# A change to a kernel

A Trainium2 kernel in raw Bass. Each change is traced through the code before it is run; then its result is given, and at the end why.

## The inputs

From the reference program:

~~~python
kernel_name = 'mk_xattn_ffn_d1_seqx_r8_1d90e1'
~~~

The reference program's inputs, by name, type and shape:

~~~text
x: float32 [4, 256, 256]
ctx_512: float32 [4, 256, 64]
mask_SxS2_bk1: bool [256, 256]
mask_BxS2_bf0: bool [4, 256]
L0_xattn_Wq: float32 [64, 64]
L0_xattn_bq: float32 [64]
L0_xattn_Wk: float32 [64, 64]
L0_xattn_bk: float32 [64]
L0_ffn_Wr: float32 [64, 256]
L0_ffn_router_bias: float32 [64]
L0_ffn_affinity: float32 [64, 4]
L0_ffn_te_W1: float32 [128, 256]
L0_ffn_te_b1: float32 [128]
L0_ffn_te_W2: float32 [4, 128]
L0_ffn_te_b2: float32 [4]
L0_ffn_Wg: float32 [64, 256, 64]
L0_ffn_Wu: float32 [64, 256, 64]
L0_ffn_Wd: float32 [64, 64, 256]
L0_ffn_Sg: float32 [2, 256, 256]
L0_ffn_Su: float32 [2, 256, 256]
L0_ffn_Sd: float32 [2, 256, 256]
~~~

## The kernel

This version passes the check below. Parts that the changes do not touch are left out, as marked.

~~~python
from contextlib import ExitStack
import concourse.bass as bass
from concourse import mybir
F32 = mybir.dt.float32
F16 = mybir.dt.float16
BF16 = mybir.dt.bfloat16
I32 = mybir.dt.int32
U32 = mybir.dt.uint32
U8 = mybir.dt.uint8
ALU = mybir.AluOpType
ACT = mybir.ActivationFunctionType
AX = mybir.AxisListType
P = 128
B, S, D = 4, 256, 256
H = 64
E, F, K, ND = 64, 64, 4, 4
NSH, HSH = 2, 256
N = B * S
NT = N // P
TPB = S // P
# ... lines 21 to 28 stand in the diff
BIG = 1e30
# ... lines 30 to 47 stand in the diff
        def sb(name, shape, dt=F32):
# ... lines 49 to 56 stand in the diff
        proj_sb = sb("proj_sb", [P, N + 2 * H + 2])
        router_sb = sb("router_sb", [P, DC * E + DC * P + ND + 1])
        wr_sb = router_sb[:, 0:DC * E].rearrange("p (c e) -> p c e", c=DC)
        te1_sb = router_sb[:, DC * E:DC * (E + P)].rearrange("p (c j) -> p c j", c=DC)
        te2_sb = router_sb[:, DC * (E + P):DC * (E + P) + ND]
        b1_sb = router_sb[:, DC * (E + P) + ND:]
# ... lines 63 to 70 left out
        hsh = sb("hsh", [P, NSH * DC, N])
# ... lines 72 to 75 left out
        sc = sb("sc", [P, 2, TPB, S])
        kneg = z[:, 0:B, :].rearrange("p b t -> p (b t)")
        aneg = z[:, B:B + TPB, :]
        xg = sb("xg", [P, XB, D])
        xgT = sb("xgT", [P, 2, DC, P])
        sg = sb("sg", [P, 2, F])
# ... lines 82 to 95 stand in the diff
        mv1 = sb("mv1", [P, NT, 2])
        mv2 = sb("mv2", [P, NT, 2])
# ... lines 98 to 121 left out
        need = sb("need", [E, 2, P])
        need_bf = sb("need_bf", [E, P], BF16)
        code8 = sb("code8", [P, NT, 8])
# ... lines 125 to 144 stand in the diff
        junk = z[:, 0, :].rearrange("p (n e) -> p n e", e=E)
        zden = sb("zden", [P, 3, NT])
        wgt = sb("wgt", [P, NJ])
        pb = [ctx.enter_context(nc.psum_tensor(f"pb{i}", [P, 512], F32)) for i in range(8)]
# ... lines 149 to 156 stand in the diff
        stat1, mv1_ok, var1, rstd1_ok, nmr1_ok, qc_ok = sem("stat1"), sem("mv1_ok"), sem("var1"), sem("rstd1_ok"), sem("nmr1_ok"), sem("qc_ok")
        score_ps, score_x, score_m, nmax_ok, exp_ok = (sem("score_ps"), sem("score_x"), sem("score_m"), sem("nmax_ok"), sem("exp_ok"))
        keep_ok, rinv_ok, x1_ok = sem("keep_ok"), sem("rinv_ok"), sem("x1_ok")
        stat2, mv2_ok, var2, rstd2_ok, nmr2_ok, z_ok = (
            sem("stat2"), sem("mv2_ok"), sem("var2"), sem("rstd2_ok"), sem("nmr2_ok"), sem("z_ok"))
        z_out = sem("z_out")
        zT_ps, zT_sb = sem("zT_ps"), sem("zT_sb")
        h1_ps, h1_ok, tl_ps, task_dve, task_exp, td_ps, tdT_ok = (
            sem("h1_ps"), sem("h1_ok"), sem("tl_ps"), sem("task_dve"), sem("task_exp"), sem("td_ps"), sem("tdT_ok"))
        logit_ps, lb_ok, top_ok, cut_ok, marked_ok, chosen_ok = (
# ... lines 167 to 175 stand in the diff
        xT_ps, xT_sb, tok_set, gu_ps, silu_ok, h_ok, hT_ps, hT_sb, y_ps, y_sb = (
            sem("xT_ps"), sem("xT_sb"), sem("tok_set"), sem("gu_ps"), sem("silu_ok"), sem("h_ok"), sem("hT_ps"),
            sem("hT_sb"), sem("y_ps"), sem("y_sb"))
        zeroed = sem("zeroed")
        y_out = [sem(f"y_out{n}") for n in range(YB)]
        back = [sem(f"back{n}") for n in range(NC)]
        pick_ok, w_step = sem("pick_ok"), sem("w_step")
        down_ps, mixed, shared_in, out_ok = sem("down_ps"), sem("mixed"), sem("shared_in"), sem("out_ok")
        def x_rows(dram, b):
            return dram[b * S:(b + 1) * S, :].rearrange("(c p) d -> p c d", p=P)
        def turn_count(eng):
# ... lines 187 to 193 stand in the diff
            def head(s):
                def which(lag):
                    if s < lag:
                        return None
                    q = s - lag
                    return (True, q, q % U, q - q % U) if q < NP else (False, q - NP, q % U, q - q % U - NP)
                return which
            for s in range(NP + HEAD * U):
                step(head(s), s % U, s - s % U - NP, s)
            n_turns, end = counts()
            with eng.Fori(HEAD, n_turns) as turn:
                for k in range(U):
                    step(lambda lag: (False, turn * U + (k - lag), (k - lag) % U, turn * U + (k - lag - (k - lag) % U)), k, turn * U, None)
            for k in range(lags - 1):
                step(lambda lag: (False, end + (k - lag), (k - lag) % U, end + (k - lag - (k - lag) % U)) if k < lag else None, k, end, None)
            return end
        @block.sync
        def _(sp):
# ... lines 212 to 214 left out
            sp.dma_start(amask_sb[:, :, :], amask.rearrange("(c p) t -> p c t", p=P)).then_inc(ld_mask, 16)
            for b in range(1, B):
                sp.dma_start(xs[:, TPB * b:TPB * (b + 1), :], x_rows(x, b)).then_inc(ld_x[b], 16)
            sp.dma_start(router_sb[:, :], router).then_inc(ld_router, 16)
            sp.dma_start(aff_sb[:, :], task).then_inc(ld_task, 16)
            sp.dma_start(b2_sb[:, :], b2.partition_broadcast(B)).then_inc(ld_b2, 16)
# ... lines 221 to 247 stand in the diff
                sp.dma_start(out[i * P:(i + 1) * P, :], xs[:, i, :]).then_inc(out_ok, 16)
            sp.wait_ge(out_ok, 16 * NT)
        @block.gpsimd
        def _(pool):
            g = nc.gpsimd
            g.memset(mhalf[:, :], -0.5).then_inc(const_ok, 1)
            g.memset(warm[:, :], 0.0).then_inc(warm_ok, 1)
# ... lines 255 to 268 stand in the diff
            def add_masks(b):
                if b == 0:
                    pool.wait_ge(aneg_ok, 1)
                    pool.wait_ge(mask_ok, 1)
                g.tensor_tensor(mb[:, :, b, :], aneg, kneg[:, b * S:(b + 1) * S].unsqueeze(1).broadcast_to([P, TPB, S]),
                                ALU.add).then_inc(mask_ok, 1)
            for b in range(B):
                t = slice(TPB * b, TPB * (b + 1))
                pool.wait_ge(var1, b + 1)
                g.tensor_tensor(rstd1[:, t], veps[:, 0, t], mhalf[:, t], ALU.pow).then_inc(rstd1_ok, 1)
# ... lines 279 to 285 stand in the diff
                t = slice(TPB * b, TPB * (b + 1))
                g.tensor_tensor(rstd2[:, t], veps[:, 1, t], mhalf[:, t], ALU.pow).then_inc(rstd2_ok, 1)
            pool.wait_ge(lmax_ok, 1)
            g.tensor_tensor(logit[:, :, :], logit[:, :, :], lmax[:, :].unsqueeze(2).broadcast_to([P, NT, E]),
# ... lines 290 to 310 left out
            n_turns = turn_count(pool)
# ... lines 312 to 330 left out
        def _(act):
# ... lines 332 to 373 left out
            def unit(n):
                act.wait_ge(unit_ps, n + 1)
                if n >= 2:
                    act.wait_ge(unit_h, n - 1)
                bank = 2 * (n % 2)
# ... lines 379 to 396 stand in the diff
                tile = which(1)
                if tile:
                    pair, q, m, r = tile
                    n = m % 2
                    act.wait_ge(gu_ps, q + 1 if pair else q + (NP + 1))
                    if not pair or q >= 2:
                        act.wait_ge(h_ok, q - 1 if pair else q + (NP - 1))
                    a.activation(sg[:, n, :], pb[2 + n][:, 0:F], ACT.Silu).then_inc(silu_ok, 1)
                tile = which(2)
                if tile:
                    pair, q, m, r = tile
                    n = m % 2
                    at = q if pair else q + NP
                    act.wait_ge(hT_ps, at + 1)
                    if not pair or q >= 2:
                        act.wait_ge(y_ps, at - 1)
                    a.activation(hT[:, n, :], pb[7][:, 0:P], ACT.Identity).then_inc(hT_sb, 1)
                tile = which(3)
                if tile:
                    pair, q, m, r = tile
                    n = m % YB
                    act.wait_ge(y_ps, q + 1 if pair else q + (NP + 1))
                    if pair and q >= YB:
                        act.wait_ge(y_out[n], 16 * (q // YB))
# ... lines 421 to 428 stand in the diff
        @block.vector
# ... lines 430 to 438 stand in the diff
                for i in range(TPB * b, TPB * (b + 1)):
                    v.bn_stats(st[:, i, :], xs[:, i, :]).then_inc(stat1, 1)
# ... lines 441 to 549 left out
            def codes():
                dve.wait_ge(rank_ps, 1)
                v.tensor_tensor(slotmap[:, :, :], pb[7][:, :].rearrange("p (i e) -> p i e", e=E), chosen[:, :, :], ALU.mult).then_inc(code_ok, 1)
                dve.wait_ge(code_ok, 1)
                for i in range(NT):
                    v.max(code8[:, i, :], slotmap[:, i, :]).then_inc(code8_ok, 1)
# ... lines 556 to 585 stand in the diff
                v.tensor_scalar(code_i[:, 3, :], code_i[:, 0, :], STEP - 1, None, ALU.bitwise_and).then_inc(code_step, 1)
                v.tensor_scalar(code_i[:, 4, :], code_i[:, 0, :], 10, None, ALU.logical_shift_right).then_inc(code_step, 1)
                dve.wait_ge(slot_ok, 1)
                for i in range(NT):
                    v.max(slot8[:, i, :], slotmap[:, i, :]).then_inc(slot8_ok, 1)
                dve.wait_ge(code_step, 6)
# ... lines 592 to 597 left out
                dve.wait_ge(code_step, 9)
                v.tensor_tensor(slot_f[:, 3, :], slot_f[:, 0, :], slot_f[:, 5, :], ALU.add).then_inc(slotf, 1)
                dve.wait_ge(slotf, 1)
                v.tensor_tensor(slot_f[:, 2, :], slot_f[:, 2, :], slot_f[:, 0, :], ALU.subtract).then_inc(slotf, 1)
                dve.wait_ge(slotf, 3)
                v.tensor_tensor(slot_f[:, 4, :], slot_f[:, 2, :], slot_f[:, 1, :], ALU.mult).then_inc(slotf, 1)
# ... lines 604 to 618 stand in the diff
                v.tensor_scalar(turns[:, 0:1], turns_f[:, :], float(HEAD + 1), None, ALU.max).then_inc(turns_step, 1)
# ... lines 620 to 642 stand in the diff
                i, k = j // K, j % K
                if j >= 4:
                    dve.wait_ge(pick_ok, j - 3)
                v.scalar_tensor_tensor(junk[:, j % 4, :], slotmap[:, i, :], slot8[:, i, k:k + 1], logit[:, i, :],
                                       ALU.is_equal, ALU.mult, accum_out=pick[:, j:j + 1]).then_inc(pick_ok, 1)
# ... lines 648 to 658 left out
            def unit(n):
                i, hc, blk = units[n]
                dve.wait_ge(unit_sb, 2 * n + 2 if n < EARLY else EARLY + n + 1)
                u = sgu_v[:, 1, n % 2, :] if n < EARLY else pb[2 * (n % 2) + 1][:, :]
                v.tensor_tensor(hsh[:, 2 * i + hc, blk * 512:(blk + 1) * 512], sgu_v[:, 0, n % 2, :], u,
                                ALU.mult).then_inc(unit_h, 1)
            for n in range(EARLY):
                unit(n)
            def step(which, k, first, s):
                tile = which(0)
                if tile:
                    pair, q, m, r = tile
                    n = m % 2
                    at = q if pair else q + NP
# ... lines 673 to 675 left out
                    v.tensor_copy(xgT[:, n, :, :], pb[n][:, 0:D].rearrange("p (c n) -> p c n", c=DC)).then_inc(xT_sb, 1)
                    if not pair:
                        v.tensor_copy(tok_now[:, m:m + 1], tok_over[:, bass.ds(q + XB, 1)]).then_inc(tok_set, 1)
                tile = which(1)
                if tile:
                    pair, q, m, r = tile
# ... lines 682 to 712 stand in the diff
                if 13 <= s < 29:
                    pick_choice(2 * (s - 13))
                    pick_choice(2 * (s - 13) + 1)
                if s == 29:
                    weights_of_choices()
            over_tiles(dve, step, 4, lambda: (turn_count(dve), last_turn_end(dve)))
            def add_choice(j):
                i, k = j // K, j % K
                dve.wait_ge(back[j % NC], 16 * (j // NC + 1))
                if k:
                    dve.wait_ge(mixed, j)
                if j == NJ - 1:
                    dve.wait_ge(shared_in, NT)
                v.scalar_tensor_tensor(xs[:, i, :], z[:, j % NC, :], wgt[:, j:j + 1], xs[:, i, :],
                                       ALU.mult, ALU.add).then_inc(mixed, 1)
# ... lines 728 to 746 left out
        def _(pe):
# ... lines 748 to 752 left out
            for b in range(B):
                pe.wait_ge(qk_sb, 2 * (b // 2 + 1))
                for c in range(TPB):
                    q0 = b * S + c * P
                    ins = t.matmul(pb[4 + b][:, c * S:(c + 1) * S], qkT[0:H, 0, q0:q0 + P], qkT[0:H, 1, b * S:(b + 1) * S],
# ... lines 758 to 771 left out
            def unit(n, g, halves=(0, 1)):
                i, hc, blk = units[n]
                if n == 0 and g == 0 and 0 in halves:
                    pe.wait_ge(ld_shared, 16)
                if 2 <= n < EARLY + 2:
                    pe.wait_ge(unit_sb, 2 * (n - 1))
                elif n >= EARLY + 2:
                    pe.wait_ge(unit_h, n - 1)
                for h in halves:
                    ins = t.matmul(pb[2 * (n % 2) + g][:, :], sgu_sb[:, i, g, h, hc * P:(hc + 1) * P],
                                   zT[:, h, blk * 512:(blk + 1) * 512], start=(h == 0), stop=(h == DC - 1),
                                   skip_group_check=True)
                if g and 1 in halves:
                    ins.then_inc(unit_ps, 1)
            for b in range(B):
                pe.wait_ge(z_ok, TPB * (b + 1))
                for h in range(DC):
                    for c in range(TPB):
                        i = TPB * b + c
                        ins = t.transpose(pb[b][:, h * S + c * P:h * S + (c + 1) * P], z[:, i, h::DC], ident[:, :])
# ... lines 792 to 796 left out
            for h in range(DC):
                ins = t.matmul(pb[5][:, 0:B], te1_sb[:, h, :], zsum[:, h, :], start=(h == 0), stop=(h == DC - 1))
# ... lines 799 to 807 left out
            for b in range(B):
                ins = t.matmul(pb[LG_BANK[b // 2]][:, b % 2 * TPB * E:(b % 2 + 1) * TPB * E].rearrange("p (i e) -> p i e", e=E),
# ... lines 810 to 821 left out
            for i in range(NT - 1):
                ins = t.matmul(pb[7][:, (i + 1) * E:].rearrange("p (i e) -> p i e", e=E), ones_bf[:, :],
                               chosen[:, i, :].unsqueeze(1).broadcast_to([P, NT - 1 - i, E]),
                               start=False, stop=(i == NT - 2), skip_group_check=True)
            ins.then_inc(rank_ps, 1)
            pe.wait_ge(logit_sb, 2)
            for i in range(NT):
                ins = t.matmul(pb[5][0:E, 0:P], chosen[:, i, :], ones_bf[:, :], start=(i == 0), stop=(i == NT - 1))
# ... lines 830 to 845 stand in the diff
                     start=False, stop=True, skip_group_check=True).then_inc(base_ps, 1)
            t.matmul(pb[5][0:E, 256:257], tri[0:E, 0:E], need_bf[:, 0:1], start=True, stop=True, skip_group_check=True)
# ... lines 848 to 855 stand in the diff
                if tile:
                    pair, q, m, r = tile
                    n = m % 2
                    at = q if pair else q + NP
                    pe.wait_ge(got[m], 16 * (q // XB + 1) if pair else r * (16 // XB) + (NP // XB + 1) * 16)
                    if not pair or q >= 2:
                        pe.wait_ge(xT_sb, at - 1)
# ... lines 863 to 881 stand in the diff
                    at = q if pair else q + NP
# ... lines 883 to 908 stand in the diff
                    n = m % 2
                    at = q if pair else q + NP
# ... lines 911 to 947 stand in the diff
            pe.wait_ge(y_sb, end + NP)
            def shared_out(i):
                if i >= 4:
                    pe.wait_ge(shared_in, i - 3)
                for q in range(NSH * DC):
                    ins = t.matmul(pb[4 + i % 4][:, 0:D], hsh[:, q, i * P:(i + 1) * P], sd_sb[:, q, :],
# ... lines 954 to 962 left out
def kernel(x, ctx_512, mask_SxS2_bk1, mask_BxS2_bf0, L0_xattn_Wq, L0_xattn_bq, L0_xattn_Wk, L0_xattn_bk,
# ... lines 964 to 972 left out
    arrays = {
# ... lines 974 to 976 left out
        "amask": mask_SxS2_bk1,
        "kmask": mask_BxS2_bf0.reshape(B * S),
        "router": np.concatenate([by_feature(L0_ffn_Wr.T).reshape(P, -1), by_feature(L0_ffn_te_W1.T).reshape(P, -1),
                                  L0_ffn_te_W2.T, L0_ffn_te_b1[:, None]], 1),
        "task": L0_ffn_affinity.T,
# ... lines 982 to 989 stand in the diff
    aps = {k: nc.dram_tensor(f"in_{k}", v.shape, mybir.dt.from_np(v.dtype), kind="ExternalInput").ap() for k, v in arrays.items()}
    out = nc.dram_tensor("out", (N, D), F32, kind="ExternalOutput").ap()
    build_xattn_moe(nc, *aps.values(), out)
    r = run_bass_kernel_spmd(nc, [{f"in_{k}": v for k, v in arrays.items()}], core_ids=[0])
    return r.results[0]["out"].reshape(B, S, D)
~~~

## The check

Each version is built for the chip and then run in the instruction-level simulator with its race detector on. The run must end, and the outputs must be finite and agree with the reference within bounds. A version can fail by a data race, a semaphore race, a deadlock, NaN or inf, wrong values, a read of memory that it has not written, or a refusal by the build. The simulator fills memory that was never written with NaN and refuses most reads of bytes that still belong to an earlier tile.

## Change 1, to the kernel above

~~~diff
--- before.py
+++ after.py
@@ -21,8 +21,10 @@
 DC = D // P
 HB = P // 2
 NP = E // 2
-MAXOV = 64
+MAXG = 64
+MAXOV = MAXG // 2
 SLOTS = (NP + MAXOV) * P
+WE = DC * 2 * F + D // 2
 STEP = N
 NJ = NT * K
 GJ = 2 * K
@@ -30,18 +32,17 @@
 SENTINEL = -3e38
 CHOSEN = 3e38
 ROUND = 12582912.0
-SKIP = 5001.0
 EPS = 1e-5
 U = 4
-HEAD = 2
 XB = 4
 YB = 4
-GU_LAG, D_LAG = 1, 3
+WB = 4
+NC = 8
+EARLY = 2
+NR = NJ // GJ
 LG_BANK = (4, 6)
-NC = 8
-EARLY = 3
-NR = NJ // GJ
-def build_xattn_moe(nc, x, proj, amask, kmask, router, task, b2, rbias, shared, wgu, wd, out):
+HEAD = 1
+def build_xattn_moe(nc, x, proj, amask, kmask, router, task, b2, rbias, shared, weights, out):
     z_dram = nc.dram_tensor("z_rows", (N, D), F32, kind="Internal").ap()
     y_dram = nc.dram_tensor("y_slots", (SLOTS, D), I32, kind="Internal").ap()
     with ExitStack() as ctx:
@@ -49,8 +50,8 @@
             return ctx.enter_context(nc.sbuf_tensor(name, shape, dt))
         def sem(name):
             return ctx.enter_context(nc.semaphore(name))
-        wgu_sb = sb("wgu_sb", [P, E, DC, 2 * F])
-        wd_sb = sb("wd_sb", [P, E // 2, D])
+        w_sb = sb("w_sb", [P, E, WE])
+        w_over = sb("w_over", [P, WB, 2, WE])
         shared_sb = sb("shared_sb", [P, NSH * 2 * DC * HSH + NSH * DC * D])
         sgu_sb = shared_sb[:, 0:NSH * 2 * DC * HSH].rearrange("p (i g c h) -> p i g c h", i=NSH, g=2, c=DC)
         sd_sb = shared_sb[:, NSH * 2 * DC * HSH:].rearrange("p (q d) -> p q d", d=D)
@@ -82,14 +83,13 @@
         hh = sb("hh", [P, 2, 2, F])
         hT = sb("hT", [P, 2, P])
         ysb = sb("ysb", [P, YB, D])
-        hh2 = sb("hh2", [P, 2, P])
         tok_now = sb("tok_now", [P, XB], U32)
         ident = sb("ident", [P, P])
         ones_bf = sb("ones_bf", [P, P], BF16)
         tri = sb("tri", [P, P], BF16)
         tri_less = sb("tri_less", [E, E], BF16)
         lanes = sb("lanes", [P, P, GJ], F16)
-        pair_lanes = sb("pair_lanes", [P, P, GJ], F16)
+        expert_keys = sb("expert_keys", [P, E, GJ], F16)
         e_step = sb("e_step", [1, E], BF16)
         tok_no = sb("tok_no", [P, NT])
         st = sb("st", [P, NT, 6])
@@ -125,20 +125,17 @@
         code_i = sb("code_i", [P, 5, NJ], I32)
         slot8 = sb("slot8", [P, NT, 8])
         slot_f = sb("slot_f", [P, 6, NJ])
-        slot_i = sb("slot_i", [P, 3, NJ], I32)
+        slot_i = sb("slot_i", [P, 2, NJ], I32)
         slot_h = sb("slot_h", [P, 2, NJ], F16)
-        oh_lane = (sc[:, :, :, :].rearrange("p a c s -> p (a c s)").bitcast(F16)
-                   .rearrange("p (n l j) -> p n l j", n=2, j=GJ))
-        oh_tile = sb("oh_tile", [P, 2, MAXOV, GJ], F16)
-        oh_val = sb("oh_val", [P, 2, MAXOV, GJ], F16)
-        empty = sb("empty", [P, MAXOV])
+        lane_no = (sc[:, :, :, :].rearrange("p a c s -> p (a c s)").bitcast(F16)
+                   .rearrange("p (n l j) -> p n l j", n=NR, j=GJ))
+        one_hots = hsh[:, 2, :].bitcast(F16).rearrange("p (w n l j) -> p w n l j", w=2, n=2, j=GJ)
+        oh_lane, oh_group = one_hots[:, 0], one_hots[:, 1]
         tok = sb("tok", [P, NP], U32)
         tok_over = sb("tok_over", [P, MAXOV + XB], U32)
         cuml = sb("cuml", [E, 1])
-        cmp = sb("cmp", [E, MAXOV], BF16)
-        tile_e = sb("tile_e", [P, 2, MAXOV], I32)
-        gu_at = sb("gu_at", [1, MAXOV + 2 * U], I32)
-        parity = sb("parity", [P, 2, MAXOV])
+        cmp = sb("cmp", [E, MAXG], BF16)
+        group_e = sb("group_e", [1, MAXG + 2 * WB], I32)
         turns_f = sb("turns_f", [1, 1])
         turns = sb("turns", [1, 2], I32)
         pick = sb("pick", [P, NJ])
@@ -149,8 +146,8 @@
         ld_proj, ld_mask, ld_router = sem("ld_proj"), sem("ld_mask"), sem("ld_router")
         ld_task, ld_b2, ld_rb, ld_shared, ld_kmask = sem("ld_task"), sem("ld_b2"), sem("ld_rb"), sem("ld_shared"), sem("ld_kmask")
         ld_x = [sem(f"ld_x{b}") for b in range(B)]
-        ld_gu = [sem(f"ld_gu{n}") for n in range(8)]
-        ld_d = [sem(f"ld_d{n}") for n in range(4)]
+        ld_w = [sem(f"ld_w{n}") for n in range(8)]
+        ld_over = [sem(f"ld_over{n}") for n in range(WB)]
         step_ok = sem("step_ok")
         const_ok, warm_ok, aneg_ok, mask_ok = sem("const_ok"), sem("warm_ok"), sem("aneg_ok"), sem("mask_ok")
         proj_ps, qk_sb = sem("proj_ps"), sem("qk_sb")
@@ -167,9 +164,9 @@
             sem("logit_ps"), sem("lb_ok"), sem("top_ok"), sem("cut_ok"), sem("marked_ok"), sem("chosen_ok"))
         rank_ps, code_ok, code8_ok, code_step = sem("rank_ps"), sem("code_ok"), sem("code8_ok"), sem("code_step")
         count_ps, need_ok, base_ps, slot_ok = sem("count_ps"), sem("need_ok"), sem("base_ps"), sem("slot_ok")
-        slot8_ok, slotf, onehot, valued, listed, tok_step = (
-            sem("slot8_ok"), sem("slotf"), sem("onehot"), sem("valued"), sem("listed"), sem("tok_step"))
-        cmp_ok, turns_step, expert_ps, expert_step, at_ok = sem("cmp_ok"), sem("turns_step"), sem("expert_ps"), sem("expert_step"), sem("at_ok")
+        slot8_ok, slotf, lane_ok, group_ok, valued, listed, tok_step = (
+            sem("slot8_ok"), sem("slotf"), sem("lane_ok"), sem("group_ok"), sem("valued"), sem("listed"), sem("tok_step"))
+        cmp_ok, turns_step, expert_ps, expert_ok = sem("cmp_ok"), sem("turns_step"), sem("expert_ps"), sem("expert_ok")
         logit_sb, lmax_ok, lsub_ok, lexp_ok = sem("logit_sb"), sem("lmax_ok"), sem("lsub_ok"), sem("lexp_ok")
         unit_ps, unit_sb, unit_h = sem("unit_ps"), sem("unit_sb"), sem("unit_h")
         got = [sem(f"got{n}") for n in range(XB)]
@@ -187,7 +184,7 @@
             eng.wait_ge(turns_step, 4)
             return eng.value_load(turns[0:1, 0:1], min_val=HEAD + 1, max_val=MAXOV // U)
         def last_turn_end(eng):
-            return eng.value_load(turns[0:1, 1:2], min_val=U, max_val=MAXOV - 2 * U) + 2 * U
+            return eng.value_load(turns[0:1, 1:2], min_val=0, max_val=MAXOV - 2 * U) + 2 * U
         units = [(0, 0, 0), (0, 0, 1), (0, 1, 0), (1, 0, 0), (1, 1, 0), (0, 1, 1), (1, 0, 1), (1, 1, 1)]
         block = ctx.enter_context(nc.Block())
         def over_tiles(eng, step, lags, counts):
@@ -221,27 +218,38 @@
             sp.dma_start(rb_sb[:, :], rbias.partition_broadcast(P)).then_inc(ld_rb, 16)
             sp.dma_start(shared_sb[:, :], shared).then_inc(ld_shared, 16)
             def load_weights(n):
-                sp.dma_start(wgu_sb[:, 8 * n:8 * (n + 1), :, :].rearrange("p e c f -> p e (c f)"),
-                             wgu[8 * n:8 * (n + 1), :, :].rearrange("e p n -> p e n")).then_inc(ld_gu[n], 16)
-                if n % 2 == 0:
-                    q = 4 * n
-                    sp.dma_start(wd_sb[:, q:q + 8, :],
-                                 wd[2 * q:2 * q + 16, :, :].rearrange("(q a) f d -> (a f) q d", a=2)).then_inc(ld_d[n // 2], 16)
+                sp.dma_start(w_sb[:, 8 * n:8 * (n + 1), :],
+                             weights[8 * n:8 * (n + 1), :, :].rearrange("e p n -> p e n")).then_inc(ld_w[n], 16)
             for n in range(4):
                 load_weights(n)
             for b in range(B):
                 sp.wait_ge(z_ok, TPB * (b + 1))
                 sp.dma_start(x_rows(z_dram, b), z[:, TPB * b:TPB * (b + 1), :]).then_inc(z_out, 16)
                 load_weights(4 + b)
+            def load_over(group, n):
+                _, experts = nc.values_load_multi_w_load_instructions(
+                    group_e[0:1, bass.ds(group, 2)], engines=[mybir.EngineType.SP], min_val=0, max_val=E - 1,
+                    skip_runtime_bounds_check_because="VectorE has bounded the expert of every group by E - 1")
+                for g, e in enumerate(experts):
+                    sp.dma_start(w_over[:, n, g, :], weights[bass.ds(e, 1), :, :].rearrange("o p n -> p (o n)")).then_inc(ld_over[n], 16)
             for t in range(NP):
                 sp.wait_ge(y_sb, t + 1)
                 sp.dma_start(y_dram[t * P:(t + 1) * P, :], ysb[:, t % YB, :].bitcast(I32)).then_inc(y_out[t % YB], 16)
+                if t in (16, 19, 22, 25):
+                    if t == 16:
+                        sp.wait_ge(expert_ok, 2)
+                    load_over((t - 16) // 3 * 2, (t - 16) // 3)
             n_turns = turn_count(sp)
-            with sp.Fori(0, n_turns) as turn:
+            def store(turn, k):
+                sp.wait_ge(y_sb, turn * U + (NP + k + 1))
+                sp.dma_start(y_dram[bass.ds((turn * U + (NP + k)) * P, P), :],
+                             ysb[:, k % YB, :].bitcast(I32)).then_inc(y_out[k % YB], 16)
+            with sp.Fori(0, n_turns - 1) as turn:
                 for k in range(U):
-                    sp.wait_ge(y_sb, turn * U + (NP + k + 1))
-                    sp.dma_start(y_dram[bass.ds((turn * U + (NP + k)) * P, P), :],
-                                 ysb[:, k % YB, :].bitcast(I32)).then_inc(y_out[k % YB], 16)
+                    store(turn, k)
+                    load_over(turn * (2 * U) + 2 * (k + WB), k % WB)
+            for k in range(U):
+                store(n_turns - 1, k)
             for i in range(NT):
                 sp.wait_ge(mixed, (i + 1) * K)
                 sp.wait_ge(shared_in, i + 1)
@@ -255,14 +263,14 @@
             g.memset(ident[:, :], 0.0).then_inc(const_ok, 1)
             g.memset(ones_bf[:, :], 1.0).then_inc(const_ok, 1)
             g.iota(lanes[:, :, :], [[1, P], [0, GJ]], base=0, channel_multiplier=0, allow_small_or_imprecise_dtypes=True).then_inc(const_ok, 1)
-            g.iota(tok_no[:, :], [[P, NT]], base=1, channel_multiplier=1, allow_small_or_imprecise_dtypes=True).then_inc(const_ok, 1)
+            g.iota(tok_no[:, :], [[P, NT]], base=-N, channel_multiplier=1, allow_small_or_imprecise_dtypes=True).then_inc(const_ok, 1)
             g.iota(e_step[:, :], [[STEP, E]], base=0, channel_multiplier=0, allow_small_or_imprecise_dtypes=True).then_inc(step_ok, 1)
             pool.wait_ge(const_ok, 3)
             g.affine_select(out=ident[:, :], in_=ident[:, :], compare_op=ALU.not_equal, fill=1.0, base=0,
                             pattern=[[-1, P]], channel_multiplier=1).then_inc(const_ok, 1)
             g.affine_select(out=tri[:, :], in_=ones_bf[:, :], compare_op=ALU.is_ge, fill=0.0, base=0,
                             pattern=[[1, P]], channel_multiplier=-1).then_inc(const_ok, 1)
-            g.memset(tri_less[:, :], float(P)).then_inc(const_ok, 1)
+            g.memset(tri_less[:, :], float(HB)).then_inc(const_ok, 1)
             pool.wait_ge(const_ok, 8)
             g.affine_select(out=tri_less[:, :], in_=tri_less[:, :], compare_op=ALU.is_gt, fill=0.0, base=0,
                             pattern=[[1, E]], channel_multiplier=-1).then_inc(const_ok, 1)
@@ -279,7 +287,7 @@
                 if b >= 1:
                     add_masks(b - 1)
             add_masks(B - 1)
-            g.iota(pair_lanes[:, :, :], [[STEP, 2], [1, HB], [0, GJ]], base=0, channel_multiplier=0,
+            g.iota(expert_keys[:, :, :], [[STEP // HB, E], [0, GJ]], base=0, channel_multiplier=0,
                    allow_small_or_imprecise_dtypes=True).then_inc(step_ok, 1)
             for b in range(B):
                 pool.wait_ge(var2, b + 1)
@@ -379,18 +387,15 @@
                 a.activation(sgu_v[:, 0, n % 2, :], pb[bank][:, :], ACT.Silu).then_inc(unit_sb, 1)
                 if n < EARLY:
                     a.activation(sgu_v[:, 1, n % 2, :], pb[bank + 1][:, :], ACT.Identity).then_inc(unit_sb, 1)
-            def value(r, tiles, base):
-                n = r % 2
-                act.wait_ge(onehot, 2 * (base + r) + 1)
-                if base + r >= 2:
-                    act.wait_ge(listed, base + r - 1)
+            def value(r):
+                act.wait_ge(lane_ok, r + 1)
                 for c in range(GJ // K):
                     i = r * GJ // K + c
-                    a.activation(oh_val[:, n, 0:tiles, c * K:(c + 1) * K], oh_tile[:, n, 0:tiles, c * K:(c + 1) * K], ACT.Identity,
+                    a.activation(lane_no[:, r, :, c * K:(c + 1) * K], oh_lane[:, r % 2, :, c * K:(c + 1) * K], ACT.Identity,
                                  scale=tok_no[:, i:i + 1]).then_inc(valued, 1)
             unit(0)
             for r in range(NR):
-                value(r, NP, 0)
+                value(r)
             for n in range(1, EARLY):
                 unit(n)
             def step(which, k, first, s):
@@ -421,8 +426,6 @@
                     elif not pair:
                         act.wait_ge(y_out[n], r * (16 // YB) + 16 * NP // YB)
                     a.activation(ysb[:, n, :], pb[4 + m % 2][:, 0:D], ACT.Identity).then_inc(y_sb, 1)
-                if s in (2, 4, 6, 8):
-                    value((s - 2) // 2, MAXOV, NR)
             over_tiles(act, step, 4, lambda: (turn_count(act), last_turn_end(act)))
             for n in range(EARLY, len(units)):
                 unit(n)
@@ -430,9 +433,8 @@
         def _(dve):
             v = nc.vector
             v.memset(xg[:, :, :], 0.0).then_inc(zeroed, 1)
-            v.memset(gu_at[:, :], 0).then_inc(at_ok, 1)
+            v.memset(group_e[:, :], 0).then_inc(expert_ok, 1)
             v.memset(tok_over[:, MAXOV:], 0).then_inc(tok_step, 1)
-            v.memset(hh2[:, :, :], 0.0).then_inc(zeroed, 1)
             def stats(b):
                 t = slice(TPB * b, TPB * (b + 1))
                 dve.wait_ge(ld_x[b], 16)
@@ -556,30 +558,34 @@
                 dve.wait_ge(code8_ok, NT)
                 v.tensor_scalar(code_i[:, 0, :].rearrange("p (i k) -> p i k", k=K), code8[:, :, 0:K], -1.0, None, ALU.add).then_inc(code_step, 1)
                 dve.wait_ge(code_step, 1)
-                v.tensor_scalar(code_i[:, 1, :], code_i[:, 0, :], 2 * STEP - 1, None, ALU.bitwise_and).then_inc(code_step, 1)
-                v.tensor_scalar(code_i[:, 2, :], code_i[:, 0, :], 11, None, ALU.logical_shift_right).then_inc(code_step, 1)
+                v.tensor_scalar(code_i[:, 1, :], code_i[:, 0, :], HB - 1, None, ALU.bitwise_and).then_inc(code_step, 1)
+                v.tensor_scalar(code_i[:, 2, :], code_i[:, 0, :], 6, None, ALU.logical_shift_right).then_inc(code_step, 1)
                 dve.wait_ge(code_step, 3)
                 v.tensor_copy(slot_h[:, :, :], code_i[:, 1:3, :]).then_inc(code_step, 1)
                 dve.wait_ge(code_step, 4)
-            def one_hot(r, tiles, lane_no, base, tile_0):
+            def one_hot_lanes(r):
+                n, cols = r % 2, slice(r * GJ, (r + 1) * GJ)
+                if r >= 2:
+                    dve.wait_ge(valued, 2 * (r - 1))
+                v.tensor_tensor(oh_lane[:, n, :, :], lanes[:, 0:HB, :],
+                                slot_h[:, 0, cols].unsqueeze(1).broadcast_to([P, HB, GJ]), ALU.is_equal).then_inc(lane_ok, 1)
+            def one_hot_groups(r, keys, base):
                 n, cols = r % 2, slice(r * GJ, (r + 1) * GJ)
                 if base + r >= 2:
                     dve.wait_ge(listed, base + r - 1)
-                    dve.wait_ge(valued, 2 * (base + r - 1))
-                v.tensor_tensor(oh_tile[:, n, 0:tiles, :], lanes[:, tile_0:tile_0 + tiles, :],
-                                slot_h[:, 1, cols].unsqueeze(1).broadcast_to([P, tiles, GJ]), ALU.is_equal).then_inc(onehot, 1)
-                v.tensor_tensor(oh_lane[:, n, :, :], lane_no[:, :, :],
-                                slot_h[:, 0, cols].unsqueeze(1).broadcast_to([P, P, GJ]), ALU.is_equal).then_inc(onehot, 1)
-            def tokens(dst, src, tiles, rounds, step):
+                v.tensor_tensor(oh_group[:, n, :, :], keys,
+                                slot_h[:, 1, cols].unsqueeze(1).broadcast_to([P, MAXG, GJ]), ALU.is_equal).then_inc(group_ok, 1)
+            def tokens(dst, src, rounds):
                 dve.wait_ge(listed, rounds)
-                v.tensor_scalar(empty[:, 0:tiles], src, 0.0, SKIP, ALU.is_equal, ALU.mult).then_inc(tok_step, 1)
-                dve.wait_ge(tok_step, step + 1)
-                v.scalar_tensor_tensor(dst, src, -1.0, empty[:, 0:tiles], ALU.add, ALU.add).then_inc(tok_step, 1)
+                for g in range(2):
+                    v.tensor_scalar(dst[g * HB:(g + 1) * HB, :], src[:, g::2], float(N), None, ALU.add).then_inc(tok_step, 1)
             def needs():
                 dve.wait_ge(count_ps, 1)
-                v.tensor_scalar(need[:, 0, :], pb[5][0:E, 0:P], 1.0 / P, 0.5 - (0.5 + HB) / P, ALU.mult, ALU.add).then_inc(need_ok, 1)
+                v.tensor_scalar(need[:, 0, :], pb[5][0:E, 0:P], float(HB), 1.0 / HB, ALU.max, ALU.mult).then_inc(need_ok, 1)
                 dve.wait_ge(need_ok, 1)
-                v.tensor_scalar(need_bf[:, :], need[:, 0, :], ROUND, -ROUND, ALU.add, ALU.add).then_inc(need_ok, 1)
+                v.tensor_scalar(need[:, 1, :], need[:, 0, :], -0.5 - 0.5 / HB, ROUND, ALU.add, ALU.add).then_inc(need_ok, 1)
+                dve.wait_ge(need_ok, 2)
+                v.tensor_scalar(need_bf[:, :], need[:, 1, :], -ROUND, None, ALU.add).then_inc(need_ok, 1)
             def slots():
                 dve.wait_ge(base_ps, 1)
                 v.tensor_tensor(slotmap[:, :, :], pb[7][:, :].rearrange("p (i e) -> p i e", e=E), chosen[:, :, :], ALU.mult).then_inc(slot_ok, 1)
@@ -604,15 +610,14 @@
                 dve.wait_ge(slotf, 4)
                 v.tensor_tensor(slot_i[:, 0, :], slot_f[:, 3, :], slot_f[:, 4, :], ALU.add).then_inc(slotf, 1)
                 dve.wait_ge(slotf, 5)
-                v.tensor_scalar(slot_i[:, 1, :], slot_i[:, 0, :], P - 1, None, ALU.bitwise_and).then_inc(slotf, 1)
-                v.tensor_scalar(slot_i[:, 2, :], slot_i[:, 0, :], 7, None, ALU.logical_shift_right).then_inc(slotf, 1)
+                v.tensor_scalar(slot_i[:, 1, :], slot_i[:, 0, :], 6, None, ALU.logical_shift_right).then_inc(slotf, 1)
+                dve.wait_ge(slotf, 6)
+                v.tensor_copy(slot_h[:, 1, :], slot_i[:, 1, :]).then_inc(slotf, 1)
                 dve.wait_ge(slotf, 7)
-                v.tensor_copy(slot_h[:, :, :], slot_i[:, 1:3, :]).then_inc(slotf, 1)
-                dve.wait_ge(slotf, 8)
             def turn_numbers():
                 dve.wait_ge(base_ps, 2)
                 v.tensor_copy(cuml[:, :], pb[5][0:E, 256:257]).then_inc(cmp_ok, 1)
-                v.tensor_scalar(turns_f[:, :], pb[5][0:1, 260:261], 1.0 / U, 0.5 - 0.5 / U, ALU.mult, ALU.add).then_inc(turns_step, 1)
+                v.tensor_scalar(turns_f[:, :], pb[5][0:1, 260:261], 0.5 / U, 0.5 - 0.25 / U, ALU.mult, ALU.add).then_inc(turns_step, 1)
                 dve.wait_ge(turns_step, 1)
                 v.tensor_scalar(turns_f[:, :], turns_f[:, :], ROUND, -ROUND, ALU.add, ALU.add).then_inc(turns_step, 1)
                 dve.wait_ge(turns_step, 2)
@@ -620,23 +625,17 @@
                 dve.wait_ge(turns_step, 3)
                 v.tensor_scalar(turns[:, 1:2], turns[:, 0:1], -2.0, float(U), ALU.add, ALU.mult).then_inc(turns_step, 1)
                 dve.wait_ge(cmp_ok, 1)
-                v.tensor_scalar(cmp[:, :], lanes[0:E, 0:MAXOV, 0], cuml[:, :], None, ALU.is_ge).then_inc(cmp_ok, 1)
-            def tile_experts():
+                v.tensor_scalar(cmp[:, :], lanes[0:E, 0:MAXG, 0], cuml[:, :], None, ALU.is_ge).then_inc(cmp_ok, 1)
+            def group_experts():
                 dve.wait_ge(expert_ps, 1)
-                v.tensor_scalar(tile_e[:, 0, :], pb[6][:, 320:320 + MAXOV], float(E - 1), None, ALU.min).then_inc(expert_step, 1)
-                dve.wait_ge(expert_step, 1)
-                dve.wait_ge(at_ok, 1)
-                v.tensor_copy(gu_at[:, GU_LAG:GU_LAG + MAXOV], tile_e[0:1, 0, :]).then_inc(at_ok, 1)
-                v.tensor_scalar(tile_e[:, 1, :], tile_e[:, 0, :], 1, None, ALU.bitwise_and).then_inc(expert_step, 1)
-                dve.wait_ge(expert_step, 2)
-                v.tensor_copy(parity[:, 1, :], tile_e[:, 1, :]).then_inc(expert_step, 1)
-                v.tensor_scalar(parity[:, 0, :], tile_e[:, 1, :], -1.0, 1.0, ALU.mult, ALU.add).then_inc(expert_step, 1)
-                dve.wait_ge(expert_step, 4)
+                dve.wait_ge(expert_ok, 1)
+                v.tensor_scalar(group_e[:, 0:MAXG], pb[6][0:1, 320:320 + MAXG], float(E - 1), None, ALU.min).then_inc(expert_ok, 1)
             codes()
             for r in range(NR):
-                one_hot(r, NP, pair_lanes, 0, 0)
+                one_hot_lanes(r)
+                one_hot_groups(r, expert_keys[:, :, :], 0)
             needs()
-            tokens(tok[:, :], pb[6][:, 128:128 + NP], NP, NR, 1)
+            tokens(tok, pb[6][0:HB, 128:128 + E], NR)
             slots()
             turn_numbers()
             def pick_choice(j):
@@ -682,31 +681,21 @@
                     n = m % 2
                     at = q if pair else q + NP
                     dve.wait_ge(silu_ok, at + 1)
-                    if pair:
-                        if q >= 2:
-                            dve.wait_ge(hT_ps, q - 1)
-                        for g in range(2):
-                            h = slice(g * HB, (g + 1) * HB)
-                            ins = v.tensor_tensor(hh2[h, n, h], sg[h, n, :], pb[2 + n][h, F:2 * F], ALU.mult)
-                        ins.then_inc(h_ok, 1)
-                    else:
-                        dve.wait_ge(hT_ps, q + (NP - 1))
-                        for par in range(2):
-                            ins = v.scalar_tensor_tensor(hh[:, n, par, :], sg[:, n, :], parity[:, par, bass.ds(q, 1)],
-                                                         pb[2 + n][:, F:2 * F], ALU.mult, ALU.mult)
-                        ins.then_inc(h_ok, 1)
+                    if not pair or q >= 2:
+                        dve.wait_ge(hT_ps, at - 1)
+                    v.tensor_tensor(hh[:, n, :, :], sg[:, n, :].unsqueeze(1).broadcast_to([P, 2, F]),
+                                    pb[2 + n][:, F:2 * F].unsqueeze(1).broadcast_to([P, 2, F]), ALU.mult).then_inc(h_ok, 1)
                 if s is None:
                     return
-                if s in (1, 3, 5, 7):
-                    one_hot((s - 1) // 2, MAXOV, lanes, NR, NP)
+                if s in (1, 2, 3, 4):
+                    one_hot_groups(s - 1, lanes[:, MAXG:2 * MAXG, :], NR)
                 if s == 9:
                     dve.wait_ge(lexp_ok, 1)
                     dve.wait_ge(z_out, 16 * B)
                     v.tensor_reduce(zden[:, 0, :], logit[:, :, :], AX.X, ALU.add).then_inc(w_step, 1)
-                if s == 11:
-                    tokens(tok_over[:, 0:MAXOV], pb[6][:, 192:192 + MAXOV], MAXOV, 2 * NR, 3)
-                if s == 12:
-                    tile_experts()
+                if s == 8:
+                    tokens(tok_over[:, 0:MAXOV], pb[6][0:HB, 192:192 + MAXG], 2 * NR)
+                    group_experts()
                     dve.wait_ge(tok_step, 5)
                     for n in range(XB):
                         v.tensor_copy(tok_now[:, n:n + 1], tok_over[:, n:n + 1]).then_inc(tok_set, 1)
@@ -830,16 +819,16 @@
             ins.then_inc(count_ps, 1)
             unit(0, 1, (1,))
             unit(1, 0)
-            def list_tokens(r, tiles, base, col):
-                pe.wait_ge(onehot, 2 * (base + r + 1))
-                pe.wait_ge(valued, 2 * (base + r + 1))
+            def list_tokens(r, base, col):
+                pe.wait_ge(group_ok, base + r + 1)
+                pe.wait_ge(valued, 2 * (r + 1))
                 for j in range(GJ):
-                    ins = t.matmul(pb[6][:, col:col + tiles], oh_lane[:, r % 2, :, j], oh_val[:, r % 2, 0:tiles, j],
+                    ins = t.matmul(pb[6][0:HB, col:col + MAXG], lane_no[:, r, :, j], oh_group[:, r % 2, :, j],
                                    start=(r == 0 and j == 0), stop=(r == NR - 1 and j == GJ - 1), skip_group_check=True)
                 ins.then_inc(listed, 1)
             for r in range(NR):
-                list_tokens(r, NP, 0, 128)
-            pe.wait_ge(need_ok, 2)
+                list_tokens(r, 0, 128)
+            pe.wait_ge(need_ok, 3)
             pe.wait_ge(code_ok, 1)
             t.matmul(pb[7][:, :].rearrange("p (i e) -> p i e", e=E), need_bf[:, :],
                      tri_less[:, :].unsqueeze(1).broadcast_to([E, NT, E]),
@@ -848,8 +837,6 @@
             t.matmul(pb[5][0:1, 260:261], need_bf[:, 0:1], ones_bf[0:E, 0:1], start=True, stop=True,
                      skip_group_check=True).then_inc(base_ps, 1)
             unit(1, 1)
-            unit(2, 0)
-            unit(2, 1)
             pe.wait_ge(unit_sb, 2 * EARLY)
             def step(which, k, first, s):
                 tile = which(0)
@@ -863,19 +850,7 @@
                     for h in range(DC):
                         ins = t.transpose(pb[n][:, h * P:(h + 1) * P], xg[:, m, h::DC], ident[:, :])
                     ins.then_inc(xT_ps, 1)
-                if s == NP - 2:
-                    pe.wait_ge(at_ok, 2)
-                    for reg, e in zip(next_gu, load_at(0)):
-                        pe.reg_mov(reg, e)
-                if s is None or s >= NP:
-                    if k == 0:
-                        gu_of[:] = [pe.snap(reg, min_val=0, max_val=E - 1) for reg in next_gu]
-                    if k < D_LAG - GU_LAG:
-                        if s is None or s >= NP + U:
-                            d_of[k] = pe.snap(last_gu[k], min_val=0, max_val=E - 1) // 2
-                    else:
-                        d_of[k] = gu_of[k - (D_LAG - GU_LAG)] // 2
-                tile = which(GU_LAG)
+                tile = which(1)
                 if tile:
                     pair, q, m, r = tile
                     n = m % 2
@@ -883,26 +858,33 @@
                     pe.wait_ge(xT_sb, at + 1)
                     if not pair or q >= 2:
                         pe.wait_ge(h_ok, at - 1)
-                    if pair:
-                        if q % 4 == 0:
-                            pe.wait_ge(ld_gu[q // 4], 16)
-                        for c in range(DC):
-                            for g in range(2):
-                                h = slice(g * HB, (g + 1) * HB)
-                                ins = t.matmul(pb[2 + n][h, 0:2 * F], xgT[:, n, c, h], wgu_sb[:, 2 * q + g, c, :],
-                                               start=(c == 0), stop=(c == DC - 1))
-                    else:
-                        for h in range(DC):
-                            ins = t.matmul(pb[2 + n][:, 0:2 * F], xgT[:, n, h, :],
-                                           wgu_sb[:, bass.ds(gu_of[k], 1), h, :].rearrange("p o f -> p (o f)"),
-                                           start=(h == 0), stop=(h == DC - 1))
+                    if not pair:
+                        pe.wait_ge(ld_over[m], r * (32 // WB) + 32)
+                    elif q % 4 == 0:
+                        pe.wait_ge(ld_w[q // 4], 16)
+                    for c in range(DC):
+                        for g in range(2):
+                            h = slice(g * HB, (g + 1) * HB)
+                            w = w_sb[:, 2 * q + g, :] if pair else w_over[:, m, g, :]
+                            ins = t.matmul(pb[2 + n][h, 0:2 * F], xgT[:, n, c, h], w[:, c * 2 * F:(c + 1) * 2 * F],
+                                           start=(c == 0), stop=(c == DC - 1))
                     ins.then_inc(gu_ps, 1)
-                if (s is None or s >= NP) and k == U - 1:
-                    for reg, e in zip(last_gu, gu_of[U - (D_LAG - GU_LAG):]):
-                        pe.reg_mov(reg, e)
-                if (s is None or s >= NP) and k == 1:
-                    for reg, e in zip(next_gu, load_at(first + U)):
-                        pe.reg_mov(reg, e)
+                tile = which(3)
+                if tile:
+                    pair, q, m, r = tile
+                    n = m % 2
+                    at = q if pair else q + NP
+                    pe.wait_ge(hT_sb, at + 1)
+                    if not pair or q >= 2:
+                        pe.wait_ge(y_sb, at - 1)
+                    for c in range(2):
+                        f = slice(c * F, (c + 1) * F)
+                        for g in range(2):
+                            h = slice(g * HB, (g + 1) * HB)
+                            w = w_sb[f, 2 * q + g, :] if pair else w_over[f, m, g, :]
+                            ins = t.matmul(pb[4 + n][h, c * P:(c + 1) * P], hT[f, n, h], w[:, DC * 2 * F:],
+                                           start=True, stop=True)
+                    ins.then_inc(y_ps, 1)
                 tile = which(2)
                 if tile:
                     pair, q, m, r = tile
@@ -911,37 +893,13 @@
                     pe.wait_ge(h_ok, at + 1)
                     if not pair or q >= 1:
                         pe.wait_ge(hT_sb, at)
-                    if pair:
-                        t.transpose(pb[7][:, 0:P], hh2[:, n, :], ident[:, :]).then_inc(hT_ps, 1)
-                    else:
-                        t.transpose(pb[7][:, 0:P], hh[:, n, :, :].rearrange("p a f -> p (a f)"), ident[:, :]).then_inc(hT_ps, 1)
-                tile = which(D_LAG)
-                if tile:
-                    pair, q, m, r = tile
-                    n = m % 2
-                    at = q if pair else q + NP
-                    pe.wait_ge(hT_sb, at + 1)
-                    if not pair or q >= 2:
-                        pe.wait_ge(y_sb, at - 1)
-                    if pair and q % 8 == 0:
-                        pe.wait_ge(ld_d[q // 8], 16)
-                    t.matmul(pb[4 + n][:, 0:D], hT[:, n, :],
-                             wd_sb[:, q, :] if pair else wd_sb[:, bass.ds(d_of[k], 1), :].rearrange("p o d -> p (o d)"),
-                             start=True, stop=True).then_inc(y_ps, 1)
-                if s in (4, 6, 8, 10):
-                    list_tokens((s - 4) // 2, MAXOV, NR, 192)
-                if s == 10:
+                    t.transpose(pb[7][:, 0:P], hh[:, n, :, :].rearrange("p a f -> p (a f)"), ident[:, :]).then_inc(hT_ps, 1)
+                if s in (2, 3, 4, 5):
+                    list_tokens(s - 2, NR, 192)
+                if s == 6:
                     pe.wait_ge(cmp_ok, 2)
-                    t.matmul(pb[6][:, 320:320 + MAXOV], ones_bf[0:E, :], cmp[:, :], start=True, stop=True,
+                    t.matmul(pb[6][0:1, 320:320 + MAXG], ones_bf[0:E, 0:1], cmp[:, :], start=True, stop=True,
                              skip_group_check=True).then_inc(expert_ps, 1)
-            gu_of, d_of = [None] * U, [None] * U
-            last_gu = [ctx.enter_context(pe.register(f"last_gu{n}")) for n in range(D_LAG - GU_LAG)]
-            next_gu = [ctx.enter_context(pe.register(f"next_gu{n}")) for n in range(U)]
-            def load_at(step):
-                _, vals = nc.values_load_multi_w_load_instructions(
-                    gu_at[0:1, bass.ds(step, 4)], engines=[mybir.EngineType.PE], min_val=0, max_val=E - 1,
-                    skip_runtime_bounds_check_because="VectorE has bounded the expert of every tile by E - 1")
-                return list(vals)
             end = over_tiles(pe, step, 4, lambda: (turn_count(pe), last_turn_end(pe)))
             pe.wait_ge(xT_sb, end + NP)
             pe.wait_ge(h_ok, end + NP)
@@ -982,8 +940,9 @@
         "b2": L0_ffn_te_b2,
         "rbias": L0_ffn_router_bias,
         "shared": np.concatenate([sgu.reshape(P, -1), sd.reshape(P, -1)], 1),
-        "wgu": np.stack([L0_ffn_Wg.reshape(E, P, DC, F), L0_ffn_Wu.reshape(E, P, DC, F)], 3).reshape(E, P, -1),
-        "wd": L0_ffn_Wd,
+        "weights": np.concatenate([
+            np.stack([L0_ffn_Wg.reshape(E, P, DC, F), L0_ffn_Wu.reshape(E, P, DC, F)], 3).reshape(E, P, -1),
+            L0_ffn_Wd.reshape(E, F, 2, D // 2).transpose(0, 2, 1, 3).reshape(E, P, D // 2)], 2),
     }
     arrays = {k: np.ascontiguousarray(v) for k, v in arrays.items()}
     nc = bacc.Bacc("TRN2", target_bir_lowering=False, num_devices=1)
~~~

### Trace

1. Hunks in order.
- Constants: MAXG=64, MAXOV=32, SLOTS=8192, WE=256+128=384, WB=4, EARLY=2, HEAD=1, NR=32/8=4.
- `w_sb` and `w_over` replace `wgu_sb` and `wd_sb`; `hh2` goes; `expert_keys` is new.
- `lane_no` [P,4,64,8] f16 aliases `sc`; `one_hots` aliases `hsh[:, 2, :]`; `group_e` is [1,72].
- Semaphores `ld_w`, `ld_over`, `lane_ok`, `group_ok`, `expert_ok`; the `last_turn_end` bound.
- SP: `load_over`, and the last turn is peeled.
- Pool: `tok_no` base -N, `tri_less`=64, `expert_keys`.
- ACT: `value(r)` runs once.
- DVE: code split by 64, one-hots, `tokens`, `needs`, turns, `group_experts`, a single `hh` product, steps moved.
- PE: `list_tokens`, `unit(2)` removed, gate/up and down per half, down issued before the transpose.
- Host: `weights`.

2. Space. `w_sb` is 98304 bytes, equal to the old 65536+32768. `w_over` adds 12288. Removed: `oh_tile` and `oh_val` (4096), `hh2` (1024), `expert_keys` in place of `pair_lanes` (1024 less), `empty`, `tile_e`, `parity` and others (about 1500). Net growth is about 4.5 KB. Many declarations are left out, so the total cannot be formed.

3. Aliases. Does `unit_h` write `hsh[:, 2]` while the one-hots live there? Units 0 and 1 write index 0 only. Index 2 is written by units 3 and 6, after DVE's tile loop, long after DVE waited `listed`≥8 at s=8. `lane_no` takes 2048 f16, which is 4096 bytes, all of `sc`. ACT writes it after `lane_ok`, which DVE raises after its attention work.

4. Lanes. `one_hot_lanes(2)` waits `valued`≥2 and `one_hot_lanes(3)` waits ≥4, the reads of the same slot by `value(0)` and `value(1)`. `oh_group` for base+r waits `listed`≥base+r-1, which frees slot r%2 (4+0 waits 3, 4+3 waits 6). PE waits `group_ok`≥base+r+1 and `valued`≥2(r+1). `slots()` rewrites only `slot_h[:,1]`, after `tokens` waited `listed`≥4, which implies all eight group and lane reads of the first pass are done. Is the lane still right for the overflow slots? The code is e·1024+rank, and slot bases are multiples of 64 (`tri_less`=64), so slot&63 = rank&63.

5. Keys. code>>6 = 16e+(rank>>6). `expert_keys` = 16e matches rank<64, and at most 1023 it is exact in f16. Overflow group = slot>>6 is compared with 64..127. `tok_no` = t-1024; adding 1024 restores t, and empty slots give 1024. `z_dram` has rows 0..1023. The gather and its bounds check are left out and are not judged.

6. `tokens`. The input is PSUM partitions 0:64 with step 2; the output for g=1 is SBUF partitions 64:128. The Trainium skill (DVE scalar operands page) counts channels from each instruction's start partition, and the start-partition refusal on its VectorE page concerns SBUF inputs only. `tok_step`: memset 1, then 2 and 3, then 4 and 5; the final totals equal the old ones, and `wait_ge(tok_step, 5)` agrees.

7. `needs`. With c=64: 1-0.5078=0.492, rounding to 0. c=65 gives 0.508→1, c=128 gives 1.492→1, c=129 gives 2. PE waits 3. Turns: G/8+0.4375 gives G=8→1, G=9→2, which is ceil(G/8), at least 2. The sum of needs is at most 64 because 4096 choices/64=64, so turns ≤8. `end` = (turns-2)·4+8 = 4·turns, minimum load value 0.

8. Bank 6. PE lists at s=2..5 after waiting `group_ok` 5..8, raised by DVE after its first `tokens` read was issued and `slots` waited on later DVE results. The expert matmul at s=6 writes bank 6. DVE reads columns 192+ at s=8 after `listed`≥8 only, before `expert_ps`. Can PE's write collide with it? At DVE step 8, `which(1)` is tile 7, waiting `silu_ok`≥8, hence `gu_ps`≥8. PE issues gate/up of tile 7 at s=8, after the s=6 matmul, and matmuls complete in program order. The expert matmul's `start` clears bits only after accumulation ended at s=5.

9. Deadlock. DVE s=1 waits `listed`≥3 (met), s=3 waits 5 (PE s=2 needs `group_ok` 5 from DVE s=1), s=4 waits 6 (PE s=3). SP at t=16 waits `expert_ok`≥2, raised at DVE s=8. No cycle.

10. `ld_over`. First loads: groups 0,2,4,6 into slots 0..3, each raising 32. PE waits r·8+32: q=0 (r=0) 32, q=4 (r=4) 64. The loop load for tile 4·turn+k+4 follows `store`, which waited `y_sb`≥NP+4·turn+k+1, so the down matmul that read slot k is complete. The next load on the semaphore needs PE to have passed the previous wait. For lagged tiles r=turn·4-4≥0 with HEAD=1. Loads cover tiles up to 4·n_turns-1; the highest group index is 63. The peeled `store(n_turns - 1, k)` uses `n_turns` after the loop.

11. Gate/up. g=0 writes quadrants 0–1, g=1 quadrants 2–3 of `pb[2+n]`; the groups are independent.

12. Down layout. `hh` holds h twice, so `hT` row a·64+f = h[f]. The host puts Wd[f, c·128+d] at partition c·64+f. Matmul c uses partitions c·64.. of both operands and writes columns c·128.. of `pb[4+n]`. Each is start and stop, so cleared bits are harmless. The values are right.

13. Down banks. The four matmuls have K=64. c=0 starts at partition 0 (row tile 0), c=1 at partition 64 (row tile 64). (c=0,g=0) and (c=1,g=0) both write `pb[4 + n][h, ...]`, partitions 0:64 of one bank; likewise g=1. Is anything between them? `for c in range(2)` issues all four back to back, and only the last carries `then_inc(y_ps, 1)`; there is no wait. The Trainium skill (TensorE page) says matmuls in distinct row groups run concurrently, starting a few ns apart. The PSUM page says different row tiles cannot access the same bank at once, that software must synchronise them, and that such writes into one bank × quadrant raise the collision error; disjoint columns do not help. The removed code used one K=128 matmul. This occurs first at PE s=3, tile 0.

14. Reordering on PE. The transpose into `pb[7]` still waits `hT_sb`≥at. ACT overwrites `hT[n]` after `y_ps`≥at-1. `hh[n]` is rewritten after `hT_ps`≥at-1. With `unit(2)` removed, `pe.wait_ge(unit_sb, 4)` equals ACT's 2+2; later n=2 waits `unit_sb` 2 and DVE waits 5.

15. Weighing. The semaphores, indices and arithmetic close in steps 3 to 12 and 14. Space and the empty-slot index 1024 rest on lines left out. The row-tile writes of step 13 into one bank and quadrant are unordered on every schedule, at the first down projection. The forecast is a PSUM bank conflict, counted as a data race.

Verdict before the run: it fails with a data race (chance of passing: 42 in 100).

### Result

The version failed with a data race.

~~~text
PsumBankConflict: PSUM bank conflict (core 0): PE WRITE(pb4) and the earlier PE WRITE(pb4) both use PSUM bank 4, partitions 0-31, and nothing orders them: the earlier instruction is PE instruction #140 and engine PE is only synchronized with PE instructions through #125. PSUM collision: two Tensor Engine matmuls from different row tiles (stationary operands at SBUF partitions 0 and 64, tiling mode 64x64) write the same PSUM bank quadrant (partitions 0-63 and 0-63) without ordering. The PE array runs different row tiles of one tiling mode concurrently; on trn2 this is NRT error 1004 (PSUM_COLLISION) at 4 or more fp32 columns per matmul and silently wrong sums at 1-2 columns.
Prior Instruction I-2284 :  PE Matmult wait:S[hT_sb]>=1 out=[dt.float32@pb4_set:[[512, 64], [1, 128]]] in=[dt.float32@w_sb_set+256:[[24576, 64], [1, 128]], dt.float32@hT_set:[[256, 64], [1, 64]]] start_tensor_calc=True stop_tensor_calc=True tile_size=(64, 64) tile_position=(0, 0) 
Current Instruction I-2286 :  PE Matmult out=[dt.float32@pb4_set+128:[[512, 64], [1, 128]]] in=[dt.float32@w_sb_set+1573120:[[24576, 64], [1, 128]], dt.float32@hT_set+16384:[[256, 64], [1, 64]]] start_tensor_calc=True stop_tensor_calc=True tile_size=(64, 64) tile_position=(64, 0) 
~~~

## Trying a fix

Step 13 found it: the message's I-2284 (row position 0) and I-2286 (row position 64) are `c=0, g=0` and `c=1, g=0` of tile 0 in `pb4`. A completion wait between the `c` rounds is missing; it keeps the packed weights and both alternating banks.

~~~diff
--- before.py
+++ after.py
@@ -175,4 +175,5 @@
             sem("hT_sb"), sem("y_ps"), sem("y_sb"))
         zeroed = sem("zeroed")
+        y_half = sem("y_half")
         y_out = [sem(f"y_out{n}") for n in range(YB)]
         back = [sem(f"back{n}") for n in range(NC)]
@@ -885,4 +886,7 @@
                             ins = t.matmul(pb[4 + n][h, c * P:(c + 1) * P], hT[f, n, h], w[:, DC * 2 * F:],
                                            start=True, stop=True)
+                        if c == 0:
+                            ins.then_inc(y_half, 1)
+                            pe.wait_ge(y_half, at + 1)
                     ins.then_inc(y_ps, 1)
                 tile = which(2)
~~~

Each tile raises `y_half` once, after both `c=0` matmuls, and PE waits for `at + 1` before `c=1` starts at row 64. The next use of the bank is already held by `y_sb`. The wait needs only earlier PE work, so it adds no cycle. One semaphore is added while the change kept their number level. The risk is a second fault behind the first, in the overflow weights or the 1024 index of empty slots. Chance of passing: 77 in 100.

The patched version passed the check.

The run confirms that the wait between the `c` rounds removes the conflict and that no second fault shows on these inputs; the patched version was not run on a chip. It cures the fault. It gives up the overlap of the two row tiles within one down projection. The increment rides on the `g=1` matmul, so `c=1, g=0` also waits for the other half; a count per `g`, each awaited before its own `c=1` matmul, is another form.

## Why change 1 failed

The rule comes from the Trainium skill's PSUM page and from the message alike: different row tiles of one tiling mode may not write one bank quadrant at once, and program order does not separate them. Before the change one full-height matmul on `hT[:, n, :]` did this work, so no second row tile existed. A chip would be harmed: at 128 fp32 columns per matmul, page and message give error 1004 (not run).

The trace in hindsight. Step 13 decided it, and its prediction of pair, bank and tile is what the run reported. Step 4's claim holds: PE waits `valued`≥2(r+1) and `group_ok`≥r+1 before each list, so `listed`≥4 covers four lane and four group one-hots. Step 2's removed sizes also recount. Steps 2 and 5 rested on left-out lines. Reaching the simulator settles space and the build's acceptance of the `tokens` operands. The patched version leaves `tokens` and the gather as they were and passes, so the empty-slot index 1024 did no harm on these inputs.

To carry over. When a change puts matmuls on different row tiles, as here where the operands start at SBUF partitions 0 and 64, list bank and quadrant of each output: two row tiles of one tiling mode must not write the same bank quadrant without a wait or an explicit drain between them, even at disjoint columns.
